# A change to a kernel

A Trainium2 kernel in raw Bass. Each change is traced through the code before it is run; then its result is given, and at the end why.

## The inputs

From the reference program:

~~~python
kernel_name = 'mk_seq_postln_d1_jaxref_r4_92e410'
~~~

The reference program's inputs, by name, type and shape:

~~~text
L0_attn_inputs: float32 [4, 2048, 256]
L0_attn_Wq: float32 [256, 256]
L0_attn_bq: float32 [256]
L0_attn_Wk: float32 [256, 256]
L0_attn_bk: float32 [256]
L0_attn_Wv: float32 [256, 256]
L0_attn_bv: float32 [256]
L0_attn_Wo: float32 [256, 256]
L0_attn_bo: float32 [256]
L0_ffn_w_gate: float32 [704, 256]
L0_ffn_w_up: float32 [704, 256]
L0_ffn_w_down: float32 [256, 704]
~~~

## The kernel

This version passes the check below. Parts that the changes do not touch are left out, as marked.

~~~python
import numpy as np
import concourse.bass as bass
from concourse import mybir
from contextlib import ExitStack
B, S, E = 4, 2048, 256
H, D = 16, 16
F = 704
TOK = B * S
P = 128
HG = 4
NG = H // HG
UNITS = B * NG
QC = 512
STEPS = UNITS * (S // QC)
KT = S // P
PARTS = 3
BIAS_ROWS = 2 * PARTS
# ... lines 18 to 21 left out
CHUNK = 512
CHUNKS = TOK // CHUNK
TILES = TOK // P
EPS = 1e-5
FP4_TIE = 1.0 - 2.0 ** -23
EXP_BITS = 0x7F800000
# ... lines 28 to 33 left out
def ring_order():
    order = []
    for g in range(KT):
        if g == CTX_GROUP:
            order.append(("ctx", 0))
        if g == MAXT_GROUP:
            order.append(("maxt", 0))
        order += [("score", HG * g + h) for h in range(HG)]
    return order
RING = ring_order()
# ... lines 44 to 78 stand in the diff
    with ExitStack() as ctx:
        sb = lambda n, s, d=f32: ctx.enter_context(nc.sbuf_tensor(n, s, d))
        sem = lambda n: ctx.enter_context(nc.semaphore(n))
        w = {n: sb(f"w{n}", [P, 2, E]) for n in "qkv"}
        bias = {n: sb(f"bias_{n}", [P, 2]) for n in "qk"}
        biasq4 = sb("biasq4", [P, 2])
        bv = sb("bv_all", [P, E])
        xT = [sb(f"xT{j}", [P, 2, CHUNK]) for j in range(2)]
        full = {n: sb(f"full_{n}", [P, 2, CHUNK]) for n in "qk"}
        rest = {n: sb(f"rest_{n}", [P, 2, CHUNK]) for n in "qk"}
# ... lines 89 to 95 stand in the diff
        wloaded, ffnw_loaded = sem("wloaded"), sem("ffnw_loaded")
        x_loaded = [sem(f"x_loaded{j}") for j in range(2)]
        proj = {n: sem(f"proj_{n}_done") for n in "qkv"}
        full_done = {n: sem(f"full_{n}_done") for n in "qk"}
        hi = {n: sem(f"hi_{n}_done") for n in "qk"}
        resid = {n: sem(f"resid_{n}_done") for n in "qk"}
        mid = {n: sem(f"mid_{n}_done") for n in "qk"}
        lo = {n: sem(f"lo_{n}_done") for n in "qk"}
        stored = {n: [sem(f"stored_{n}{j}") for j in range(2)] for n in "qk"}
        v_done = sem("v_done")
        bias_done = sem("bias_done")
        q_sems = [sem(f"wquant{i}") for i in range(8)]
# ... lines 108 to 126 stand in the diff
                for n in "qkv":
                    sp.dma_start(w[n][:], io[f"w{n}"].rearrange("(k p) n -> p k n", p=P)).then_inc(wloaded, 16)
                for n in "qk":
                    sp.dma_start(bias[n][:], io[f"b{n}"].rearrange("(m p) -> p m", p=P),
                                 allow_slow_non_contiguous=True).then_inc(wloaded, 16)
                xv = io["xT"].rearrange("(k p) t -> p k t", p=P)
                for j in range(2):
# ... lines 134 to 140 stand in the diff
                sp.dma_start(keep["ident"][:], io["ident"]).then_inc(ffnw_loaded, 16)
                sp.dma_start(keep["ident16"][:], io["ident16"]).then_inc(ffnw_loaded, 16)
                def chunk(v, j, last):
                    if not last:
                        sp.wait_ge(proj["v"], 2 * v + j + 1)
                        sp.dma_start(xT[j][:], xv[:, :, bass.ds((2 * v + j + 2) * CHUNK, CHUNK)]).then_inc(x_loaded[j], 16)
                    for n in "qk":
                        sp.wait_ge(lo[n], 2 * v + j + 1)
                        for m in range(2):
                            for g in range(2):
                                u = (v // 2) * NG + 2 * m + g
                                col = ((v % 2) * 2 + j) * CHUNK
                                sp.dma_start(
                                    dst[n][bass.ds(u, 1), :, :, bass.ds(col, CHUNK)].rearrange("u p r t -> r (u p) t"),
                                    parts[n][j][64 * g:64 * g + 64, :, m, :]).then_inc(stored[n][j], 16)
                with sp.Fori(0, CHUNKS // 2 - 1) as v:
                    for j in range(2):
                        chunk(v, j, False)
                for j in range(2):
                    chunk(CHUNKS // 2 - 1, j, True)
                for n in "qk":
                    for j in range(2):
                        sp.wait_ge(stored[n][j], STORES * (CHUNKS // 2))
            @block.tensor
            def _(pe):
                pe.wait_ge(wloaded, 6 * 16)
                def chunk(v, j, first):
                    c = 2 * v + j
                    pe.wait_ge(x_loaded[j], 16 * v + 16)
                    for n in "qk":
                        if not (first and j == 0):
                            pe.wait_ge(full_done[n], 2 * c)
                        for m in range(2):
                            for k in range(2):
                                mm = nc.tensor.matmul(bank[n][:, m * CHUNK:(m + 1) * CHUNK],
                                                      w[n][:, k, m * P:(m + 1) * P], xT[j][:, k, :],
                                                      start=k == 0, stop=k == 1)
                        mm.then_inc(proj[n], 1)
                    if not (first and j == 0):
                        pe.wait_ge(v_done, c)
                    for t in range(CHUNK // P):
                        for k in range(2):
                            mm = nc.tensor.matmul(bank["v"][:, t * E:(t + 1) * E], xT[j][:, k, t * P:(t + 1) * P],
                                                  w["v"][:, k, :], start=k == 0, stop=k == 1)
                    mm.then_inc(proj["v"], 1)
                for j in range(2):
                    chunk(0, j, True)
# ... lines 188 to 195 stand in the diff
                        mm = nc.tensor.transpose(tbank[0:cols, n % 2, i * rows:(i + 1) * rows], a, keep["ident"][0:rows, 0:rows])
                    mm.then_inc(wt_done, 1)
            @block.scalar
            def _(act):
                act.wait_ge(wloaded, 6 * 16)
                nc.scalar.mul(biasq4[:], bias["q"][:], 0.25).then_inc(bias_done, 1)
                act.wait_ge(bias_done, 1)
                use = {"q": (biasq4, 0.25), "k": (bias["k"], 1.0)}
                def chunk(v, j, first):
                    c = 2 * v + j
                    for n in "qk":
                        act.wait_ge(proj[n], c + 1)
                        if not (first and j == 0):
                            act.wait_ge(resid[n], c)
                            act.wait_ge(hi[n], c)
                        for m in range(2):
                            nc.scalar.activation(full[n][:, m, :], bank[n][:, m * CHUNK:(m + 1) * CHUNK], ACT.Identity,
                                                 bias=use[n][0][:, m:m + 1], scale=use[n][1]).then_inc(full_done[n], 1)
                        act.wait_ge(full_done[n], 2 * c + 2)
                        if not first:
                            act.wait_ge(stored[n][j], STORES * v)
                        nc.scalar.copy(parts[n][j][:, 0], full[n][:]).then_inc(hi[n], 1)
                    for n in "qk":
                        act.wait_ge(resid[n], c + 1)
                        nc.scalar.copy(parts[n][j][:, 1], rest[n][:]).then_inc(mid[n], 1)
                for j in range(2):
                    chunk(0, j, True)
# ... lines 223 to 229 stand in the diff
                        a = a.rearrange("p (c n) -> p c n", n=rows)
                    nc.scalar.copy(out, a).then_inc(wt_evac, 1)
            @block.vector
            def _(dve):
                dve.wait_ge(wloaded, 6 * 16)
                def chunk(v, j, first):
                    c = 2 * v + j
                    for n in "qk":
                        dve.wait_ge(hi[n], c + 1)
                        if not (first and j == 0):
                            dve.wait_ge(lo[n], c)
                        nc.vector.tensor_tensor(rest[n][:], full[n][:], parts[n][j][:, 0], ALU.subtract).then_inc(resid[n], 1)
                    dve.wait_ge(proj["v"], c + 1)
                    nc.vector.tensor_tensor(keep["v"][:, bass.ds(c * 4, 4), :],
                                            bank["v"][:].rearrange("p (t e) -> p t e", e=E),
                                            bv[:].unsqueeze(1).to_broadcast([P, 4, E]), ALU.add).then_inc(v_done, 1)
# ... lines 246 to 266 stand in the diff
    QT = QC // P
    with ExitStack() as ctx:
        sb = lambda n, s, d=f32: ctx.enter_context(nc.sbuf_tensor(n, s, d))
        ps = lambda n, s: ctx.enter_context(nc.psum_tensor(n, s, f32))
        sem = lambda n: ctx.enter_context(nc.semaphore(n))
# ... lines 272 to 301 left out
        def after(it, j):
            return (it, 1) if j == 0 else (it + 1, 0)
        LAST = STEPS // 2 - 1
        def registers(eng, name, n):
            return [eng.alloc_register(f"{name}{i}") for i in range(n)]
        def held(eng, reg, value, most):
            if isinstance(value, int):
                return value
            eng.reg_mov(reg, value)
            return eng.snap(reg, min_val=0, max_val=most)
        def over_steps(eng, body):
            for j in range(2):
                body(0, j, j == 0, False)
            with eng.Fori(1, LAST) as it:
# ... lines 316 to 319 left out
        with nc.Block() as block:
            @block.sync
            def _(sp):
                for par in range(2):
                    sp.dma_start(kst[6 * D:K_ALL, par * ROW:(par + 1) * ROW], io["krows"]).then_inc(loaded, 16)
                def load(u, par):
                    at = par * ROW
                    qsrc = scratch["q"][bass.ds(u, 1)].rearrange("u p (d h) t -> (u p d) (h t)", h=HG)
                    ksrc = scratch["k"][bass.ds(u, 1)].rearrange("u p (d h) t -> (u p d) (h t)", h=HG)
                    row = 0
                    for n in (3, 2, 1):
                        sp.dma_start(qst[row:row + n * D, bass.ds(at, ROW)], qsrc[0:n * D, :]).then_inc(loaded, 16)
                        row += n * D
                    sp.dma_start(qst[row:row + BIAS_ROWS, bass.ds(at, ROW)],
                                 io["qrows"][bass.ds(u % NG, 1)].rearrange("g r t -> (g r) t")).then_inc(loaded, 16)
                    row = 0
                    for part, n in enumerate((3, 2, 1)):
                        for _ in range(n):
                            sp.dma_start(kst[row:row + D, bass.ds(at, ROW)],
                                         ksrc[part * D:(part + 1) * D, :]).then_inc(loaded, 16)
                            row += D
                def store_max(it, j):
                    sp.wait_ge(m_evac, 2 * it + j + 1)
                    dst = qst[K_MAX:K_ALL, :].rearrange("r (a h t) -> r a h t", a=2, h=HG)
                    dst = dst[:, bass.ds(unit(it) % 2, 1), :, bass.ds(((it % 2) * 2 + j) * QC, QC)]
                    sp.dma_start(dst.rearrange("r a h t -> r (a h) t"), mrows[:, :]).then_inc(m_rows, 16)
                cdst = scratch["ctx"].rearrange("(b c t p) (g e) -> b c g p t e", b=B, c=S // QC, p=P, g=NG)
                def store_ctx(it, j):
                    sp.wait_ge(ctx_norm, 2 * it + j + 1)
                    d = cdst[bass.ds(unit(it) // NG, 1), bass.ds((it % 2) * 2 + j, 1), bass.ds(unit(it) % NG, 1)]
                    sp.dma_start(d.rearrange("b c g p t e -> p (b c g t) e"), ctxn[:]).then_inc(ctx_stored, 16)
                load(0, 0)
                store_max(0, 0)
                def four_steps(u, first, last):
                    if not last:
                        if not first:
                            sp.wait_ge(score, 4 * TICKS * u)
                        load(u + 1, (u + 1) % 2)
                    for i in range(4):
                        it, j = 2 * u + i // 2, i % 2
                        if not (first and i == 0):
                            store_ctx(*((it, 0) if j else (it - 1, 1)))
                        if not (last and i == 3):
                            store_max(*after(it, j))
                four_steps(0, True, False)
                with sp.Fori(1, UNITS - 1) as u:
# ... lines 366 to 368 left out
                sp.wait_ge(ctx_stored, 16 * STEPS)
            @block.gpsimd
            def _(pool):
# ... lines 372 to 375 left out
                def copy(it, j):
                    nc.gpsimd.tensor_tensor(vb[j][:, :, :, D:D + 1], ones[:], ones[:], ALU.mult).then_inc(ones_ready, 1)
                    u = unit(it)
                    src = keep["v"][:, bass.ds((u // NG) * KT, KT), bass.ds((u % NG) * (HG * D), HG * D)]
                    nc.gpsimd.tensor_copy(vb[j][:, :, :, 0:D], src.rearrange("p t (h d) -> p t h d", h=HG)).then_inc(v_ready, 1)
# ... lines 381 to 387 left out
            def _(pe):
                def max_slot(b, kb, n):
                    qt, h, half = n // (2 * HG), n // 2 % HG, n % 2
                    kb = kb + (h * S + half * 1024)
                    for i in range(2):
                        mm = nc.tensor.matmul(mbank[n % 2][:, i * 512:(i + 1) * 512],
                                              qst[0:K_MAX, bass.ds(b + (h * S + qt * P), P)],
                                              kst[0:K_MAX, bass.ds(kb + i * 512, 512)], start=True, stop=True)
                    mm.then_inc(mscore, 1)
                def max_transposes(step, bank):
                    pe.wait_ge(m_lo, step + 1)
                    out = ring[bank][:].bitcast(bf16)
                    for t in range(QT):
                        mm = nc.tensor.transpose(out[0:2 * HG, t * P:(t + 1) * P],
                                                 mparts[:, t].rearrange("p a h -> p (a h)"), keep["ident16"][:])
                    mm.then_inc(m_tr, 1)
                def pv_group(exps, step, j, g):
# ... lines 405 to 408 left out
                    for h in range(HG):
                        mm = nc.tensor.matmul(pvbank[32 * h:32 * h + 32, :], vb[j][:, g, h, :],
                                              probs[:, (HG * g + h) % (2 * HG), :], start=g == 0, stop=g == KT - 1)
                    mm.then_inc(pv, 1)
# ... lines 413 to 436 left out
                def step_body(it, j, first, last):
# ... lines 438 to 454 left out
                    for g in range(KT):
                        if g == CTX_GROUP and not first:
# ... lines 457 to 459 left out
                            for t in range(QT):
                                mm = nc.tensor.transpose(ring[n % 3][:, t * P:(t + 1) * P],
                                                         ctxT[:, t * P:(t + 1) * P], keep["ident"][:])
                            mm.then_inc(ctx_tr, 1)
# ... lines 464 to 469 left out
                        for h in range(HG):
# ... lines 471 to 477 left out
                            if h % 2 == 0:
# ... lines 479 to 482 left out
                                elif slot >= SLOTS and not no_second:
                                    pe.wait_ge(mslot, slots_done + (SLOTS + slot - 1))
                                    max_slot(queries2, keys2, slot - SLOTS)
                        if g:
                            if g == 1 and not first:
                                pe.wait_ge(ctx_copied, step)
                            pv_group(exps, step, j, g - 1)
                        elif not first:
# ... lines 491 to 497 left out
                for t in range(QT):
                    mm = nc.tensor.transpose(ring[n % 3][:, t * P:(t + 1) * P], ctxT[:, t * P:(t + 1) * P], keep["ident"][:])
                mm.then_inc(ctx_tr, 1)
            @block.scalar
            def _(act):
                def evacuate_max(step):
                    act.wait_ge(m_tr, step + 1)
                    nc.scalar.copy(mrows[:], ring[RING_AT["maxt", 0] % 3][:].bitcast(bf16)[0:2 * HG, 0:QC]).then_inc(m_evac, 1)
                def copy_ctx(step):
                    act.wait_ge(pv, KT * (step + 1))
                    nc.scalar.copy(ctxT[:], pvbank[:]).then_inc(ctx_copied, 1)
                evacuate_max(0)
                regs = registers(act, "act_base", 3)
                def step_body(it, j, first, last):
                    step = held(act, regs[0], 2 * it + j, STEPS)
                    scores = held(act, regs[1], TICKS * (2 * it + j), TICKS * STEPS)
                    groups = held(act, regs[2], KT * (2 * it + j), KT * STEPS)
                    act.get_value_cache().nocache = True
                    for t in range(TICKS):
                        g = t // HG
                        if t % HG == 0 and not (first and g < 2):
                            act.wait_ge(pv, groups + (g - 1))
                        if t == HG and not first:
# ... lines 521 to 530 left out
            def _(dve):
                def reduce_slot(slots, n):
                    dve.wait_ge(mscore, slots + (n + 1))
                    nc.vector.tensor_reduce(smax[:, n:n + 1], mbank[n % 2][:], axis=AX.X, op=ALU.max).then_inc(mslot, 1)
                def finish_max(slots, step):
# ... lines 536 to 538 left out
                    nc.vector.tensor_reduce(negm[:].rearrange("p t h -> p (t h)"), smax[:].rearrange("p (n a) -> p n a", a=2),
                                            axis=AX.X, op=ALU.max, negate=True).then_inc(m_neg, 1)
# ... lines 541 to 543 left out
                    nc.vector.tensor_tensor(mparts[:, :, 1, :], negm[:], mparts[:, :, 0, :], ALU.subtract).then_inc(m_lo, 1)
                def norm_ctx(step, first_store):
# ... lines 546 to 549 left out
                    nc.vector.reciprocal(rden[:], a[:, :, :, D]).then_inc(ctx_rden, 1)
                    dve.wait_ge(ctx_rden, step + 1)
                    nc.vector.tensor_tensor(ctxn[:].rearrange("p t (h d) -> p t h d", h=HG), a[:, :, :, 0:D],
                                            rden[:].unsqueeze(3).to_broadcast([P, QT, HG, D]), ALU.mult).then_inc(ctx_norm, 1)
# ... lines 554 to 560 left out
                def step_body(it, j, first, last):
# ... lines 562 to 567 left out
                    for n in range(EARLY, SLOTS):
                        if n == at and not first:
# ... lines 570 to 578 left out
def ffn_block(nc, io, keep, scratch):
    ACT, ALU, AX = mybir.ActivationFunctionType, mybir.AluOpType, mybir.AxisListType
    f32 = fp32()
    NB1, NB2 = E // 16, F // 16
    HT = 6
    with ExitStack() as ctx:
        sb = lambda n, s, d=f32: ctx.enter_context(nc.sbuf_tensor(n, s, d))
        ps = lambda n, s: ctx.enter_context(nc.psum_tensor(n, s, f32))
        sem = lambda n: ctx.enter_context(nc.semaphore(n))
        wo = sb("wo", [P, 2, E])
        bo = sb("bo_all", [P, E])
        mhalf = sb("minus_half", [P, 1])
        eps = sb("eps", [P, 1])
# ... lines 592 to 598 stand in the diff
        mv = [sb(f"mean_var{i}", [P, 2]) for i in range(2)]
        ve = [sb(f"var_eps{i}", [P, 1]) for i in range(2)]
        rstd = [sb(f"rstd{i}", [P, 1]) for i in range(2)]
        q1, t1, am1, sc1, rs1 = sb("q1", [P, E]), sb("t1", [P, E]), sb("am1", [P, NB1]), sb("sc1", [P, NB1]), sb("rs1", [P, NB1])
        q2, t2, am2, sc2, rs2 = sb("q2", [P, F]), sb("t2", [P, F]), sb("am2", [P, NB2]), sb("sc2", [P, NB2]), sb("rs2", [P, NB2])
        xq, hq = sb("xq", [P, E]), sb("hq", [P, F])
# ... lines 605 to 611 stand in the diff
        s = {n: sem(f"f_{n}") for n in names}
        s_q1 = [sem(f"f_q1_{i}") for i in range(8)]
        s_q2 = [sem(f"f_q2_{i}") for i in range(8)]
        in_loaded = [sem(f"f_in{i}") for i in range(4)]
        out_stored = [sem(f"f_out{i}") for i in range(2)]
# ... lines 617 to 628 stand in the diff
            n = 4 * v2 + j2
            if isinstance(v, int) and not 0 <= n < TILES:
                return None
            return n, v2, j2
        def positive(n):
            return not isinstance(n, int) or n > 0
        with nc.Block() as block:
            @block.sync
            def _(sp):
                sp.dma_start(wo[:], io["wo"].rearrange("(k p) n -> p k n", p=P)).then_inc(const, 16)
                sp.dma_start(bo[:], io["bo"].partition_broadcast(P)).then_inc(const, 16)
                def load(t):
                    n, v2, j2 = t
                    for dst, src in ((cx, scratch["ctx"]), (xn, io["x"])):
                        sp.dma_start(dst[:, j2, :], src[bass.ds(n * P, P), :]).then_inc(in_loaded[j2], 16)
# ... lines 644 to 650 stand in the diff
                        load(ahead)
                    if done:
                        n, v2, j2 = done
                        sp.wait_ge(s["out_done"], n + 1)
                        sp.dma_start(io["out"][bass.ds(n * P, P), :], ot[:, j2 % 2, :]).then_inc(out_stored[j2 % 2], 16)
                over_tiles(sp, body)
                for i in range(2):
                    sp.wait_ge(out_stored[i], 16 * (TILES // 2))
            @block.gpsimd
# ... lines 660 to 667 stand in the diff
                    pool.wait_ge(s[f"ve{i + 1}"], n + 1)
                    nc.gpsimd.tensor_tensor(rstd[i][:], ve[i][:], mhalf[:], ALU.pow).then_inc(s[f"rstd{i + 1}"], 1)
                def scale(out, q, sc, nb):
                    return nc.gpsimd.tensor_tensor(out[:].rearrange("p (b w) -> p b w", w=16), q[:].rearrange("p (b w) -> p b w", w=16),
                                                   sc[:].unsqueeze(2).to_broadcast([P, nb, 16]), ALU.mult)
# ... lines 673 to 680 stand in the diff
                        if positive(n):
                            pool.wait_ge(s["y1"], n)
                        nc.gpsimd.tensor_tensor(xb[:], xn[:, j2, :], bo[:], ALU.add).then_inc(s["xb_done"], 1)
                    if t := tile(v, j, 0):
                        pool.wait_ge(s_q1[7], t[0] + 1)
# ... lines 686 to 692 stand in the diff
                        scale(hq, q2, sc2, NB2).then_inc(s["hq_done"], 1)
                over_tiles(pool, body)
            @block.tensor
            def _(pe):
# ... lines 697 to 737 stand in the diff
                        mm.then_inc(s["hb_tr"], 1)
                    if t := tile(v, j, 1):
                        n = t[0]
                        pe.wait_ge(s["cT_done"], n + 1)
                        if positive(n):
                            pe.wait_ge(s["y1"], n)
# ... lines 744 to 750 stand in the diff
                        if positive(n):
                            pe.wait_ge(s["z1"], n)
                        for k in range(HT):
                            w = min(P, F - k * P)
# ... lines 755 to 787 stand in the diff
                    if here:
                        n = here[0]
# ... lines 790 to 830 stand in the diff
    scratch = {
        "q": nc.dram_tensor("q_parts", (UNITS, PARTS, D * HG, S), bf16, kind="Internal").ap(),
        "k": nc.dram_tensor("k_parts", (UNITS, PARTS, D * HG, S), bf16, kind="Internal").ap(),
        "ctx": nc.dram_tensor("context", (TOK, E), f32, kind="Internal").ap(),
    }
    with ExitStack() as ctx:
        sb = lambda n, s, d=f32: ctx.enter_context(nc.sbuf_tensor(n, s, d))
        keep = {"ident": sb("ident", [P, P]), "ident16": sb("ident16", [P, P], bf16),
                "gu": sb("gate_up_T", [P, 2, 2, F]), "down": sb("down_T", [P, 6, E])}
        with ExitStack() as vctx:
            keep["v"] = vctx.enter_context(nc.sbuf_tensor("v_all", [P, TOK // P, E], f32))
            project_block(nc, io, keep, scratch)
            attend_block(nc, io, keep, scratch)
        ffn_block(nc, io, keep, scratch)
# ... lines 845 to 847 left out
def shape_constants():
    x = (2.0 ** 8) ** (1.0 / H)
    rest, pieces = np.array([1.0 / x ** (i + 1) for i in range(H)], np.float32), []
    for _ in range(PARTS):
        piece = (bfloat16_bits(rest).astype(np.uint32) << 16).view(np.float32)
        pieces.append(piece)
        rest = rest - piece
    rows = np.stack(pieces + pieces).reshape(BIAS_ROWS, NG, HG, 1)
    qrows = np.broadcast_to(rows, (BIAS_ROWS, NG, HG, S)).transpose(1, 0, 2, 3).reshape(NG, BIAS_ROWS, ROW)
# ... lines 857 to 861 left out
    return {"qrows": bfloat16_bits(qrows), "krows": bfloat16_bits(krows), "ident": eye, "ident16": bfloat16_bits(eye)}
def kernel(**inputs):
# ... lines 864 to 866 left out
    x = a["inputs"].reshape(TOK, E)
    order = np.arange(E).reshape(NG, HG, D).transpose(0, 2, 1).reshape(-1)
    arrays = {
        "x": x, "xT": np.ascontiguousarray(x.T),
        "wq": np.ascontiguousarray(a["Wq"][:, order]), "wk": np.ascontiguousarray(a["Wk"][:, order]), "wv": a["Wv"],
# ... lines 872 to 876 left out
    io = {n: nc.dram_tensor(f"in_{n}", v.shape, mybir.dt.from_np(v.dtype), kind="ExternalInput").ap()
# ... lines 878 to 880 left out
    io["out"] = nc.dram_tensor("out", (TOK, E), fp32(), kind="ExternalOutput").ap()
    build(nc, io)
    r = run_bass_kernel_spmd(nc, [{f"in_{n}": v for n, v in arrays.items()}], core_ids=[0])
    return r.results[0]["out"].reshape(B, S, E)
~~~

## The check

Each version is built for the chip and then run in the instruction-level simulator with its race detector on. The run must end, and the outputs must be finite and agree with the reference within bounds. A version can fail by a data race, a semaphore race, a deadlock, NaN or inf, wrong values, a read of memory that it has not written, or a refusal by the build. The simulator fills memory that was never written with NaN and refuses most reads of bytes that still belong to an earlier tile.

## Change 1, to the kernel above

~~~diff
--- before.py
+++ after.py
@@ -44,35 +44,37 @@
 RING_AT = {what: n for n, what in enumerate(RING)}
 def fp32():
     return mybir.dt.float32
-def quantise(nc, dve, x, q, scale, tmp, nb, done, first, before_scale=None, before_q=None):
+def quantise(nc, dve, jobs):
     ALU, AX = mybir.AluOpType, mybir.AxisListType
     i32 = mybir.dt.int32
-    amax, rs, t = tmp
-    s_amax, s_scale, s_rs, s_xn, s_a, s_c, s_t, s_q = done
-    n = first + 1
-    x3 = x.rearrange("p (b w) -> p b w", w=16)
-    q3 = q.rearrange("p (b w) -> p b w", w=16)
-    nc.vector.tensor_reduce(amax, x3, axis=AX.X, op=ALU.max, apply_absolute_value=True).then_inc(s_amax, 1)
-    dve.wait_ge(s_amax, n)
-    if before_scale:
-        before_scale()
-    nc.vector.tensor_scalar(scale, amax, 1.0 / 6.0, 1e-12, ALU.mult, ALU.max).then_inc(s_scale, 1)
-    dve.wait_ge(s_scale, n)
-    nc.vector.reciprocal(rs, scale).then_inc(s_rs, 1)
-    dve.wait_ge(s_rs, n)
-    if before_q:
-        before_q()
-    shape = list(x3.shape)
-    nc.vector.scalar_tensor_tensor(q3, x3, FP4_TIE, rs.unsqueeze(2).to_broadcast(shape),
-                                   ALU.mult, ALU.mult).then_inc(s_xn, 1)
-    dve.wait_ge(s_xn, n)
-    nc.vector.tensor_scalar(t.bitcast(i32), q.bitcast(i32), EXP_BITS, None, ALU.bitwise_and).then_inc(s_a, 1)
-    dve.wait_ge(s_a, n)
-    nc.vector.tensor_scalar(t, t, 1.0, 1.5 * 2.0 ** 22, ALU.max, ALU.mult).then_inc(s_c, 1)
-    dve.wait_ge(s_c, n)
-    nc.vector.tensor_tensor(q, q, t, ALU.add).then_inc(s_t, 1)
-    dve.wait_ge(s_t, n)
-    nc.vector.tensor_tensor(q, q, t, ALU.subtract).then_inc(s_q, 1)
+    blocks = lambda a: a.rearrange("p (b w) -> p b w", w=16)
+    for x, q, scale, (amax, rs, c), done, n, ready, used, normed in jobs:
+        if ready is not None:
+            dve.wait_ge(ready, n + 1)
+        nc.vector.tensor_reduce(amax, blocks(x), axis=AX.X, op=ALU.max, apply_absolute_value=True).then_inc(done[0], 1)
+    for x, q, scale, (amax, rs, c), done, n, ready, used, normed in jobs:
+        dve.wait_ge(done[0], n + 1)
+        if used is not None:
+            dve.wait_ge(used, n)
+        nc.vector.tensor_scalar(scale, amax, 1.0 / 6.0, 1e-12, ALU.mult, ALU.max).then_inc(done[1], 1)
+    for x, q, scale, (amax, rs, c), done, n, ready, used, normed in jobs:
+        dve.wait_ge(done[1], n + 1)
+        nc.vector.reciprocal(rs, scale).then_inc(done[2], 1)
+    for x, q, scale, (amax, rs, c), done, n, ready, used, normed in sorted(jobs, key=lambda job: job[8] is not None):
+        if normed is None:
+            dve.wait_ge(done[2], n + 1)
+            nc.vector.scalar_tensor_tensor(blocks(q), blocks(x), FP4_TIE, rs.unsqueeze(2).to_broadcast(list(blocks(x).shape)),
+                                           ALU.mult, ALU.mult).then_inc(done[3], 1)
+            dve.wait_ge(done[3], n + 1)
+        else:
+            dve.wait_ge(normed, n + 1)
+        nc.vector.tensor_scalar(c.bitcast(i32), q.bitcast(i32), EXP_BITS, None, ALU.bitwise_and).then_inc(done[4], 1)
+        dve.wait_ge(done[4], n + 1)
+        nc.vector.tensor_scalar(c, c, 1.0, 1.5 * 2.0 ** 22, ALU.max, ALU.mult).then_inc(done[5], 1)
+        dve.wait_ge(done[5], n + 1)
+        nc.vector.tensor_tensor(q, q, c, ALU.add).then_inc(done[6], 1)
+        dve.wait_ge(done[6], n + 1)
+        nc.vector.tensor_tensor(q, q, c, ALU.subtract).then_inc(done[7], 1)
 def project_block(nc, io, keep, scratch):
     ACT, ALU = mybir.ActivationFunctionType, mybir.AluOpType
     f32, bf16 = fp32(), mybir.dt.bfloat16
@@ -89,7 +91,7 @@
         parts = {n: [sb(f"parts_{n}{j}", [P, PARTS, 2, CHUNK], bf16) for j in range(2)] for n in "qk"}
         bank = {n: ctx.enter_context(nc.psum_tensor(f"proj_{n}", [P, 2 * CHUNK], f32)) for n in "qkv"}
         tbank = ctx.enter_context(nc.psum_tensor("wt_bank", [P, 2, 512], f32))
-        wg = [sb(f"w_rows{n}", [88, 8 * E]) for n in range(2)]
+        wgu = sb("gate_up_rows", [88, 2 * 8 * E])
         wd = sb("wd_rows", [P, 2 * F])
         amax, wsc, wrs = (sb(n, [P, 44]) for n in ("w_amax", "w_scale", "w_rs"))
         wt, wq = sb("w_tmp", [P, F]), sb("w_q", [P, F])
@@ -108,19 +110,18 @@
         w_done, wt_done, wt_evac = sem("w_done"), sem("wt_done"), sem("wt_evac")
         STORES = 16 * 4
         dst = {"q": scratch["q"], "k": scratch["k"]}
-        slices = [(wg[n][:, s * 512:(s + 1) * 512], 88, 32) for n in range(2) for s in range(4)] \
-            + [(wd[:, c * F:(c + 1) * F], P, 44) for c in range(2)]
+        SLICES = [(88, 2 * 8 * E // 16 // 8), (P, 2 * F // 16 // 8)]
         groups = []
         for n in range(2):
             for k in range(2):
                 for half in range(2):
-                    src = [wg[n][:, j * E + k * P:j * E + (k + 1) * P] for j in range(4 * half, 4 * half + 4)]
-                    groups.append((src, 88, P, keep["gu"][:, k, n, half * 352:half * 352 + 352], 4 * n + 2 * half + 2))
+                    src = [wgu[:, (8 * n + i) * E + k * P:(8 * n + i) * E + (k + 1) * P] for i in range(4 * half, 4 * half + 4)]
+                    groups.append((src, 88, P, keep["gu"][:, k, n, half * 352:half * 352 + 352]))
         for c in range(2):
             src = [wd[:, c * F + k * P:c * F + (k + 1) * P] for k in range(5)]
-            groups.append((src[0:4], P, P, keep["down"][:, 0:4, c * P:(c + 1) * P], 9 + c))
-            groups.append((src[4:5], P, P, keep["down"][:, 4:5, c * P:(c + 1) * P], 9 + c))
-            groups.append(([wd[:, c * F + 5 * P:(c + 1) * F]], P, 64, keep["down"][0:64, 5:6, c * P:(c + 1) * P], 9 + c))
+            groups.append((src[0:4], P, P, keep["down"][:, 0:4, c * P:(c + 1) * P]))
+            groups.append((src[4:5], P, P, keep["down"][:, 4:5, c * P:(c + 1) * P]))
+            groups.append(([wd[:, c * F + 5 * P:(c + 1) * F]], P, 64, keep["down"][0:64, 5:6, c * P:(c + 1) * P]))
         with nc.Block() as block:
             @block.sync
             def _(sp):
@@ -134,7 +135,7 @@
                     sp.dma_start(xT[j][:], xv[:, :, j * CHUNK:(j + 1) * CHUNK]).then_inc(x_loaded[j], 16)
                 sp.dma_start(bv[:], io["bv"].partition_broadcast(P)).then_inc(wloaded, 16)
                 for n, name in enumerate(("wgate", "wup")):
-                    sp.dma_start(wg[n][:].rearrange("p (j k) -> p j k", j=8),
+                    sp.dma_start(wgu[:, n * 8 * E:(n + 1) * 8 * E].rearrange("p (j k) -> p j k", j=8),
                                  io[name].rearrange("(j p) k -> p j k", p=88)).then_inc(ffnw_loaded, 16)
                 sp.dma_start(wd[:].rearrange("p (c k) -> p c k", c=2),
                              io["wdown"].rearrange("(c p) k -> p c k", p=P)).then_inc(ffnw_loaded, 16)
@@ -188,8 +189,8 @@
                 with pe.Fori(1, CHUNKS // 2) as v:
                     for j in range(2):
                         chunk(v, j, False)
-                for n, (src, rows, cols, _, after) in enumerate(groups):
-                    pe.wait_ge(w_done, after)
+                for n, (src, rows, cols, _) in enumerate(groups):
+                    pe.wait_ge(w_done, CHUNKS)
                     if n >= 2:
                         pe.wait_ge(wt_evac, n - 1)
                     for i, a in enumerate(src):
@@ -223,7 +224,7 @@
                 with act.Fori(1, CHUNKS // 2) as v:
                     for j in range(2):
                         chunk(v, j, False)
-                for n, (src, rows, cols, out, _) in enumerate(groups):
+                for n, (src, rows, cols, out) in enumerate(groups):
                     act.wait_ge(wt_done, n + 1)
                     a = tbank[0:cols, n % 2, 0:len(src) * rows]
                     if len(out.shape) == 3:
@@ -246,21 +247,22 @@
                     for n in "qk":
                         dve.wait_ge(mid[n], c + 1)
                         nc.vector.tensor_tensor(parts[n][j][:, 2], rest[n][:], parts[n][j][:, 1], ALU.subtract).then_inc(lo[n], 1)
+                    rows, nb = SLICES[j]
+                    x = (wgu if j == 0 else wd)[:, bass.ds(v * (nb * 16), nb * 16)]
+                    q = wq[0:rows, 0:nb * 16]
+                    if first and j == 0:
+                        dve.wait_ge(ffnw_loaded, 5 * 16)
+                    quantise(nc, dve, [(x, q, wsc[0:rows, 0:nb], (amax[0:rows, 0:nb], wrs[0:rows, 0:nb], wt[0:rows, 0:nb * 16]),
+                                        q_sems, c, None, None if first and j == 0 else w_done, None)])
+                    dve.wait_ge(q_sems[7], c + 1)
+                    nc.vector.tensor_tensor(x.rearrange("p (b w) -> p b w", w=16), q.rearrange("p (b w) -> p b w", w=16),
+                                            wsc[0:rows, 0:nb].unsqueeze(2).to_broadcast([rows, nb, 16]),
+                                            ALU.mult).then_inc(w_done, 1)
                 for j in range(2):
                     chunk(0, j, True)
                 with dve.Fori(1, CHUNKS // 2) as v:
                     for j in range(2):
                         chunk(v, j, False)
-                dve.wait_ge(ffnw_loaded, 5 * 16)
-                for n, (x, rows, nb) in enumerate(slices):
-                    q = wq[0:rows, 0:nb * 16]
-                    quantise(nc, dve, x, q, wsc[0:rows, 0:nb],
-                             (amax[0:rows, 0:nb], wrs[0:rows, 0:nb], wt[0:rows, 0:nb * 16]), nb, q_sems, n,
-                             before_scale=(lambda: dve.wait_ge(w_done, n)) if n else None)
-                    dve.wait_ge(q_sems[7], n + 1)
-                    nc.vector.tensor_tensor(x.rearrange("p (b w) -> p b w", w=16), q.rearrange("p (b w) -> p b w", w=16),
-                                            wsc[0:rows, 0:nb].unsqueeze(2).to_broadcast([rows, nb, 16]),
-                                            ALU.mult).then_inc(w_done, 1)
 def attend_block(nc, io, keep, scratch):
     ACT, ALU, AX = mybir.ActivationFunctionType, mybir.AluOpType, mybir.AxisListType
     f32, bf16 = fp32(), mybir.dt.bfloat16
@@ -592,7 +594,9 @@
         cx = sb("ctx_in", [P, 4, E])
         xn = sb("x_in", [P, 4, E])
         cT, xqT, hqT = sb("cT", [P, 2 * P]), sb("xqT", [P, 2 * P]), sb("hqT", [P, HT * P])
-        xb, y, z = sb("xb", [P, E]), sb("y", [P, E]), sb("z", [P, E])
+        xb, y, z = sb("xb", [P, E]), sb("y", [P, E]), sb("z", [P, 2, E])
+        mone, tie = sb("minus_one", [P, 1]), sb("tie", [P, NB2])
+        nmean, nbias, rs2t = sb("nmean2", [P, 1]), sb("nbias2", [P, 1]), sb("rs2_tie", [P, NB2])
         x1 = sb("x1", [P, 4, E])
         ot = sb("out_tile", [P, 2, E])
         st = [sb(f"stats{i}", [P, 6]) for i in range(2)]
@@ -605,7 +609,7 @@
         sg, h = sb("silu_gate", [P, 2, F // 2]), sb("h", [P, F])
         G = ps("gu_bank", [P, 4, 512])
         HB, TB, OB, DB = ps("h_bank", [P, 512]), ps("t_bank", [P, 512]), ps("o_bank", [P, 512]), ps("d_bank", [P, 512])
-        names = """c_tr x_tr gu wo_mm ha_tr hb_tr down
+        names = """c_tr x_tr gu wo_mm rs2_tie xn2 nmean2 nbias2 ha_tr hb_tr down
                    cT_done xqT_done silu ha_done hb_done
                    xb_done ve1 ve2 rstd1 rstd2 xq_done hq_done
                    y1 st1 ag1 z1 st2 ag2 x1_done out_done h_done""".split()
@@ -617,12 +621,12 @@
         const = sem("f_const")
         mset = sem("f_mset")
         def over_tiles(eng, body):
-            for i in range(-1, 4):
+            for i in range(-2, 8):
                 body(i // 4, i % 4)
-            with eng.Fori(1, TILES // 4 - 1) as v:
+            with eng.Fori(2, TILES // 4 - 1) as v:
                 for j in range(4):
                     body(v, j)
-            for i in range(TILES - 4, TILES + 3):
+            for i in range(TILES - 4, TILES + 4):
                 body(i // 4, i % 4)
         def tile(v, j, off):
             v2, j2 = v + (j + off) // 4, (j + off) % 4
@@ -644,7 +648,7 @@
                 for n in range(4):
                     load((n, 0, n))
                 def body(v, j):
-                    here, ahead, done = tile(v, j, 0), tile(v, j, 4), tile(v, j, -3)
+                    here, ahead, done = tile(v, j, 0), tile(v, j, 4), tile(v, j, -4)
                     if here and ahead:
                         sp.wait_ge(s["c_tr"], here[0] + 1)
                         sp.wait_ge(s["xb_done"], here[0] + 1)
@@ -660,8 +664,10 @@
             def _(pool):
                 nc.gpsimd.memset(mhalf[:], -0.5).then_inc(mset, 1)
                 nc.gpsimd.memset(eps[:], EPS).then_inc(mset, 1)
+                nc.gpsimd.memset(mone[:], -1.0).then_inc(mset, 1)
+                nc.gpsimd.memset(tie[:], FP4_TIE).then_inc(mset, 1)
                 pool.wait_ge(const, 32)
-                pool.wait_ge(mset, 2)
+                pool.wait_ge(mset, 4)
                 def rsqrt(i, n):
                     pool.wait_ge(s[f"ag{i + 1}"], n + 1)
                     nc.gpsimd.tensor_tensor(ve[i][:], mv[i][:, 1:2], eps[:], ALU.add).then_inc(s[f"ve{i + 1}"], 1)
@@ -673,8 +679,20 @@
                 def body(v, j):
                     if t := tile(v, j, 0):
                         rsqrt(0, t[0])
-                    if t := tile(v, j, -3):
-                        rsqrt(1, t[0])
+                    if t := tile(v, j, -4):
+                        n = t[0]
+                        if positive(n):
+                            pool.wait_ge(s["out_done"], n)
+                        rsqrt(1, n)
+                        nc.gpsimd.tensor_tensor(nmean[:], mv[1][:, 0:1], mone[:], ALU.mult).then_inc(s["nmean2"], 1)
+                        pool.wait_ge(s["nmean2"], n + 1)
+                        nc.gpsimd.tensor_tensor(nbias[:], nmean[:], rstd[1][:], ALU.mult).then_inc(s["nbias2"], 1)
+                    if t := tile(v, j, -2):
+                        n = t[0]
+                        pool.wait_ge(s_q2[2], n + 1)
+                        nc.gpsimd.tensor_tensor(rs2t[:], rs2[:], tie[:], ALU.mult).then_inc(s["rs2_tie"], 1)
+                        pool.wait_ge(s["rs2_tie"], n + 1)
+                        scale(q2, h, rs2t, NB2).then_inc(s["xn2"], 1)
                     if t := tile(v, j, 1):
                         n, v2, j2 = t
                         pool.wait_ge(in_loaded[j2], 32 * (v2 + 1))
@@ -686,7 +704,7 @@
                         if positive(t[0]):
                             pool.wait_ge(s["x_tr"], t[0])
                         scale(xq, q1, sc1, NB1).then_inc(s["xq_done"], 1)
-                    if t := tile(v, j, -1):
+                    if t := tile(v, j, -2):
                         pool.wait_ge(s_q2[7], t[0] + 1)
                         if positive(t[0]):
                             pool.wait_ge(s["hb_tr"], t[0])
@@ -697,41 +715,16 @@
                 pe.wait_ge(const, 32)
                 ident = keep["ident"]
                 def body(v, j):
-                    if t := tile(v, j, 1):
-                        n, v2, j2 = t
-                        pe.wait_ge(in_loaded[j2], 32 * (v2 + 1))
-                        if positive(n - 3):
-                            pe.wait_ge(s["ha_done"], n - 3)
-                        for k in range(2):
-                            mm = nc.tensor.transpose(HB[:, k * P:(k + 1) * P], cx[:, j2, k * P:(k + 1) * P], ident[:])
-                        mm.then_inc(s["c_tr"], 1)
-                    if t := tile(v, j, -1):
-                        n = t[0]
-                        pe.wait_ge(s["xq_done"], n + 1)
-                        if positive(n - 1):
-                            pe.wait_ge(s["hb_done"], n - 1)
-                        for k in range(2):
-                            mm = nc.tensor.transpose(TB[:, k * P:(k + 1) * P], xq[:, k * P:(k + 1) * P], ident[:])
-                        mm.then_inc(s["x_tr"], 1)
-                        pe.wait_ge(s["xqT_done"], n + 1)
-                        if positive(n):
-                            pe.wait_ge(s["silu"], n)
-                            pe.wait_ge(s["h_done"], n)
-                        for half in range(4):
-                            for k in range(2):
-                                mm = nc.tensor.matmul(G[:, half, 0:F // 2], xqT[:, k * P:(k + 1) * P],
-                                                      keep["gu"][:, k, half // 2, (half % 2) * 352:(half % 2) * 352 + 352],
-                                                      start=k == 0, stop=k == 1)
-                        mm.then_inc(s["gu"], 1)
-                    if t := tile(v, j, -2):
+                    if t := tile(v, j, -3):
                         n = t[0]
                         pe.wait_ge(s["hq_done"], n + 1)
-                        ahead = tile(v, j, 1)
-                        if ahead:
+                        if ahead := tile(v, j, 1):
                             pe.wait_ge(s["cT_done"], ahead[0] + 1)
                         for k in range(3):
                             mm = nc.tensor.transpose(HB[:, k * P:(k + 1) * P], hq[:, k * P:(k + 1) * P], ident[:])
                         mm.then_inc(s["ha_tr"], 1)
+                        if ahead := tile(v, j, -2):
+                            pe.wait_ge(s["xqT_done"], ahead[0] + 1)
                         for k in range(3, HT):
                             w = min(P, F - k * P)
                             mm = nc.tensor.transpose(TB[0:w, (k - 3) * P:(k - 2) * P], hq[:, k * P:k * P + w], ident[:])
@@ -744,7 +737,27 @@
                         for k in range(2):
                             mm = nc.tensor.matmul(OB[:, 0:E], cT[:, k * P:(k + 1) * P], wo[:, k, :], start=k == 0, stop=k == 1)
                         mm.then_inc(s["wo_mm"], 1)
-                    if t := tile(v, j, -2):
+                    if t := tile(v, j, 2):
+                        n, v2, j2 = t
+                        pe.wait_ge(in_loaded[j2], 32 * (v2 + 1))
+                        if positive(n - 4):
+                            pe.wait_ge(s["ha_done"], n - 4)
+                        elif n > 0:
+                            pe.wait_ge(s["cT_done"], n)
+                        for k in range(2):
+                            mm = nc.tensor.transpose(HB[:, k * P:(k + 1) * P], cx[:, j2, k * P:(k + 1) * P], ident[:])
+                        mm.then_inc(s["c_tr"], 1)
+                    if t := tile(v, j, -1):
+                        n = t[0]
+                        pe.wait_ge(s["xq_done"], n + 1)
+                        if positive(n - 1):
+                            pe.wait_ge(s["hb_done"], n - 1)
+                        elif n > 0:
+                            pe.wait_ge(s["xqT_done"], n)
+                        for k in range(2):
+                            mm = nc.tensor.transpose(TB[:, k * P:(k + 1) * P], xq[:, k * P:(k + 1) * P], ident[:])
+                        mm.then_inc(s["x_tr"], 1)
+                    if t := tile(v, j, -3):
                         n = t[0]
                         pe.wait_ge(s["ha_done"], n + 1)
                         pe.wait_ge(s["hb_done"], n + 1)
@@ -755,33 +768,53 @@
                             mm = nc.tensor.matmul(DB[:, 0:E], hqT[0:w, k * P:(k + 1) * P], keep["down"][0:w, k, :],
                                                   start=k == 0, stop=k == HT - 1)
                         mm.then_inc(s["down"], 1)
+                    if t := tile(v, j, -1):
+                        n = t[0]
+                        pe.wait_ge(s["xqT_done"], n + 1)
+                        if positive(n):
+                            pe.wait_ge(s["silu"], n)
+                            pe.wait_ge(s["h_done"], n)
+                        for half in range(4):
+                            for k in range(2):
+                                mm = nc.tensor.matmul(G[:, half, 0:F // 2], xqT[:, k * P:(k + 1) * P],
+                                                      keep["gu"][:, k, half // 2, (half % 2) * 352:(half % 2) * 352 + 352],
+                                                      start=k == 0, stop=k == 1)
+                        mm.then_inc(s["gu"], 1)
                 over_tiles(pe, body)
             @block.scalar
             def _(act):
                 def body(v, j):
-                    if t := tile(v, j, 1):
+                    if t := tile(v, j, -3):
+                        act.wait_ge(s["ha_tr"], t[0] + 1)
+                        nc.scalar.copy(hqT[:, 0:3 * P], HB[:, 0:3 * P]).then_inc(s["ha_done"], 1)
+                        act.wait_ge(s["hb_tr"], t[0] + 1)
+                        nc.scalar.copy(hqT[:, 3 * P:5 * P], TB[:, 0:2 * P]).then_inc(s["hb_half"], 1)
+                        nc.scalar.copy(hqT[0:64, 5 * P:6 * P], TB[0:64, 2 * P:3 * P]).then_inc(s["hb_done"], 1)
+                    if t := tile(v, j, 2):
                         act.wait_ge(s["c_tr"], t[0] + 1)
                         nc.scalar.copy(cT[:], HB[:, 0:2 * P]).then_inc(s["cT_done"], 1)
                     if t := tile(v, j, -1):
                         act.wait_ge(s["x_tr"], t[0] + 1)
                         nc.scalar.copy(xqT[:], TB[:, 0:2 * P]).then_inc(s["xqT_done"], 1)
+                    if t := tile(v, j, -4):
+                        n, v2, j2 = t
+                        act.wait_ge(s["nbias2"], n + 1)
+                        if positive(2 * v2 + j2 // 2):
+                            act.wait_ge(out_stored[j2 % 2], 16 * (2 * v2 + j2 // 2))
+                        nc.scalar.activation(ot[:, j2 % 2, :], z[:, j2 % 2, :], ACT.Identity, bias=nbias[:],
+                                             scale=rstd[1][:]).then_inc(s["out_done"], 1)
+                    if t := tile(v, j, -1):
                         act.wait_ge(s["gu"], t[0] + 1)
                         nc.scalar.activation(sg[:], G[:, 0:2, 0:F // 2], ACT.Silu).then_inc(s["silu"], 1)
-                    if t := tile(v, j, -2):
-                        act.wait_ge(s["ha_tr"], t[0] + 1)
-                        nc.scalar.copy(hqT[:, 0:3 * P], HB[:, 0:3 * P]).then_inc(s["ha_done"], 1)
-                        act.wait_ge(s["hb_tr"], t[0] + 1)
-                        nc.scalar.copy(hqT[:, 3 * P:5 * P], TB[:, 0:2 * P]).then_inc(s["hb_half"], 1)
-                        nc.scalar.copy(hqT[0:64, 5 * P:6 * P], TB[0:64, 2 * P:3 * P]).then_inc(s["hb_done"], 1)
                 s["hb_half"] = sem("f_hb_half")
                 over_tiles(act, body)
             @block.vector
             def _(dve):
                 def body(v, j):
-                    here, gate, done = tile(v, j, 0), tile(v, j, -1), tile(v, j, -3)
+                    here, gate, done = tile(v, j, 0), tile(v, j, -2), tile(v, j, -4)
                     def stats(i, src, n):
                         dve.wait_ge(s["y1" if i == 0 else "z1"], n + 1)
-                        nc.vector.bn_stats(st[i][:], src[:]).then_inc(s[f"st{i + 1}"], 1)
+                        nc.vector.bn_stats(st[i][:], src).then_inc(s[f"st{i + 1}"], 1)
                         dve.wait_ge(s[f"st{i + 1}"], n + 1)
                     def aggregate(i):
                         nc.vector.bn_aggr(mv[i][:], st[i][:]).then_inc(s[f"ag{i + 1}"], 1)
@@ -790,41 +823,38 @@
                         dve.wait_ge(s["wo_mm"], n + 1)
                         dve.wait_ge(s["xb_done"], n + 1)
                         nc.vector.tensor_tensor(y[:], OB[:, 0:E], xb[:], ALU.add).then_inc(s["y1"], 1)
-                        stats(0, y, n)
+                        stats(0, y[:], n)
                     if done:
                         n, _, j2 = done
                         dve.wait_ge(s["down"], n + 1)
-                        if positive(n):
-                            dve.wait_ge(s["out_done"], n)
-                        nc.vector.tensor_tensor(z[:], DB[:, 0:E], x1[:, j2, :], ALU.add).then_inc(s["z1"], 1)
+                        if positive(n - 1):
+                            dve.wait_ge(s["out_done"], n - 1)
+                        nc.vector.tensor_tensor(z[:, j2 % 2, :], DB[:, 0:E], x1[:, j2, :], ALU.add).then_inc(s["z1"], 1)
                     if here:
                         aggregate(0)
                     if done:
-                        stats(1, z, n)
-                        if not here:
-                            aggregate(1)
+                        n, _, j2 = done
+                        if positive(n):
+                            dve.wait_ge(s["nmean2"], n)
+                        stats(1, z[:, j2 % 2, :], n)
+                    if gate:
+                        n = gate[0]
+                        dve.wait_ge(s["silu"], n + 1)
+                        nc.vector.tensor_tensor(h[:].rearrange("p (a n) -> p a n", a=2), sg[:], G[:, 2:4, 0:F // 2], ALU.mult).then_inc(s["h_done"], 1)
+                    if done:
+                        aggregate(1)
+                    jobs = []
                     if here:
                         n, _, j2 = here
                         dve.wait_ge(s["rstd1"], n + 1)
                         nc.vector.tensor_scalar(x1[:, j2, :], y[:], mv[0][:, 0:1], rstd[0][:], ALU.subtract, ALU.mult).then_inc(s["x1_done"], 1)
-                        if done:
-                            aggregate(1)
-                        dve.wait_ge(s["x1_done"], n + 1)
-                        free = (lambda: dve.wait_ge(s["xq_done"], n)) if positive(n) else None
-                        quantise(nc, dve, x1[:, j2, :], q1[:], sc1[:], (am1[:], rs1[:], t1[:]), NB1, s_q1, n, before_scale=free)
-                    if done:
-                        n, v2, j2 = done
-                        dve.wait_ge(s["rstd2"], n + 1)
-                        if positive(2 * v2 + j2 // 2):
-                            dve.wait_ge(out_stored[j2 % 2], 16 * (2 * v2 + j2 // 2))
-                        nc.vector.tensor_scalar(ot[:, j2 % 2, :], z[:], mv[1][:, 0:1], rstd[1][:], ALU.subtract, ALU.mult).then_inc(s["out_done"], 1)
+                        jobs.append((x1[:, j2, :], q1[:], sc1[:], (am1[:], rs1[:], t1[:]), s_q1, n,
+                                     s["x1_done"], s["xq_done"] if positive(n) else None, None))
                     if gate:
                         n = gate[0]
-                        dve.wait_ge(s["silu"], n + 1)
-                        nc.vector.tensor_tensor(h[:].rearrange("p (a n) -> p a n", a=2), sg[:], G[:, 2:4, 0:F // 2], ALU.mult).then_inc(s["h_done"], 1)
-                        dve.wait_ge(s["h_done"], n + 1)
-                        free = (lambda: dve.wait_ge(s["hq_done"], n)) if positive(n) else None
-                        quantise(nc, dve, h[:], q2[:], sc2[:], (am2[:], rs2[:], t2[:]), NB2, s_q2, n, before_scale=free)
+                        jobs.append((h[:], q2[:], sc2[:], (am2[:], rs2[:], t2[:]), s_q2, n,
+                                     s["h_done"], s["hq_done"] if positive(n) else None, s["xn2"]))
+                    quantise(nc, dve, jobs[::-1])
                 over_tiles(dve, body)
 def build(nc, io):
     f32, bf16 = fp32(), mybir.dt.bfloat16
~~~

### Trace

1. Hunks in order.
   - `quantise` takes a job list with eight `done` semaphores and `ready`, `used`, `normed`.
   - `wg` pair becomes `wgu` [88, 4096]; `SLICES`; `groups` lose their count.
   - Sync loads into `wgu`; PE waits `w_done` for `CHUNKS`; the ScalarE unpack follows.
   - Weight quantisation moves into VectorE `chunk`.
   - FFN: `z` gets two slots; `mone`, `tie`, `nmean`, `nbias`, `rs2t` are new; four semaphores are added.
   - `over_tiles` ranges widen; output moves to offset -4, hidden quantisation to -2, down to -3, `c_tr` to +2.
   - Pool computes nbias and q2; PE, ScalarE and VectorE bodies are reordered; ScalarE writes `ot`.

2. Weight slices. `SLICES` gives (88, 32) and (128, 11), so widths are 512 and 176. For v = 0, 3, 7 the `wgu` offsets are 0, 1536, 3584, ending at 4096. The `wd` offsets are 0, 528, 1232, ending at 1408. Everything is covered once and widths are multiples of 16. The loop has 8 trips of two, so `w_done` reaches 16 = `CHUNKS`, which PE awaits. Columns `(8 * n + i) * E` match the load at `n * 8 * E`.

3. Are the weights loaded before the first reduce? At c = 0 VectorE waits `ffnw_loaded` for 80. Five DMAs (gate, up, down, two identities) supply 80, all issued before Sync's `chunk`. Later chunks follow on the same queue, and PE reaches `ident` through `w_done`. No cycle arises.

4. Reuse of `wsc`, `wrs`, `wt`, `wq` at chunk c. `used` waits `w_done` for c before writing `wsc`, and the other three come later. `amax` is written earlier, but its last reader incremented `done[1]`, which was awaited. The next reduce reads a slice disjoint from the one being rewritten. Closed.

5. Tile coverage. i runs -2..7, then v = 2..14 gives 8..59, then 60..67. Offset +2 reaches tile 0 at i = -2; offset -4 reaches tile 63 at i = 67. In the loop +4 tops at 63 and -4 starts at 4, so the missing bounds test for register values is harmless.

6. HB bank. Body i on PE: ha_tr(i-3), wo_mm(i+1), c_tr(i+2). Before ha_tr, `cT_done` must be i+2, which drains tile i+1. Before c_tr of n = i+2, `ha_done` must be n-4 = i-2, which drains tile i-3. At i = 2, n = 4 there is no ha yet and the `elif` waits `cT_done` for 4. At i = 3 it waits `ha_done` 1. At i = 63 nothing is ahead; the prior writer ha(59) was drained by the down step's wait. Closed.

7. TB bank. hb_tr(i-3) waits `xqT_done` i-1, draining x_tr(i-2). x_tr(i-1) waits `hb_done` i-2. At i = 2 the `elif` waits `xqT_done` 1; at i = 3 it waits `hb_done` 1. At i = 66 the previous writer hb(62) was drained before down(62).

8. Does ScalarE overwrite `cT`, `xqT` or `hqT` while PE reads? c_tr(i+2) follows wo_mm(i+1), x_tr(i-1) follows gu(i-2), and ha_tr(i-3) follows down(i-4). The Trainium skill's TensorE page says matmuls complete in program order, so each increment covers the older reader.

9. Four slots of `x1`. Tile i and tile i-4 share a slot. VectorE forms z from `x1` first, and `stats` waits `z1` before the later `x1` write. `z` slot n%2 was last read by output n-2; the wait `out_done` n-1 covers it, and n = 0, 1 touch fresh slots.

10. Does nbias read `rstd[1]` before the pow lands? Pool waits only `nmean2`, not `rstd2`. nmean was issued after pow on Pool, whose queue is strict FIFO by the Trainium skill's PSUM page. The GPSIMD page adds that each core works its own partitions, starts N+1 only after finishing its share of N, and that completion needs all eight cores. A completed nmean therefore means pow finished; a reader on other cores' partitions is not involved. ScalarE gets `rstd[1]` and `nbias` through `nbias2`. Closed.

11. Overwriting those: Pool waits `out_done` n before rsqrt(1, n), so output n-1 has read `rstd[1]` and `nbias`. `mv[1]` is rewritten after VectorE waits `nmean2` n; both Pool reads precede that. `st[1]` has the same cover.

12. q2 now has two writing engines. Pool waits `s_q2[2]` n+1. VectorE reached that reciprocal after `h_done` n+1 and `hq_done` n, so `h` is complete and old `q2` was consumed. VectorE waits `xn2` n+1 before the bitwise step, which also protects `h`, `rs2`, `rs2t` from the next tile. `t2` follows through `hq_done`; `t1`, `q1`, `sc1` through `xq_done`.

13. Deadlock, middle body i, all earlier bodies done. V1 needs wo_mm(i) and xb(i), both from i-1. PE c_tr needs ha_done(i-3), from its own first part. PE gu(i-1) needs xqT(i-1), after c_tr and x_tr already issued, and h(i-2), whose silu is from i-1. Pool nbias(i-4) needs ag2(i-4), placed before VectorE's rstd1 wait; ag1(i) precedes too. VectorE's `xn2` wait needs Pool work that needs only its reciprocal; `sorted` puts the x1 job first and needs no unmet Pool value. Pool xq(i) and hq(i-2) follow. Output needs nbias(i-4). No cycle. At i = -2 and -1 only loads, c_tr, wo_mm(0) and xb(0) run; at 64..67 waits only drop out.

14. Store path: output n waits `out_stored` 16*(n//2) in its parity slot, with Sync storing after `out_done` n+1. Counts end at 16*32.

15. Values and legality. `z*rstd - mean*rstd` equals the old form within rounding. `h*(rs*tie)` differs from `(h*tie)*rs` by last bits, enough only for near-ties. Pool operands are all SBUF; a per-partition `scale` is allowed on ScalarE. Pool issues four memsets and waits 4. PSUM remains 8 banks; G banks 0-1 and 2-3 are read separately and gu waits both readers.

16. Nothing found fails. The riskiest new access is nbias reading `rstd[1]`, closed by `pool.wait_ge(s["nmean2"], n + 1)` with Pool's order. Unseen lines and register use in the longer loops leave a small remainder. The forecast is a pass.

Verdict before the run: it passes the check (chance of passing: 83 in 100).

### Result

The version passed the check.

## Why change 1 passed

A near version failed with a data race:

~~~text
RaceCondition: Single-core race (core 0)
WRITE(rstd1) without proper synchronization with prior op READ(rstd1) which is Activation instruction #4810, but this WRITE is only synchronized with Activation instructions through #4809.
Prior Instruction I-9953 : ACT Activation wait:S[f_out1]>=480 out=[dt.float32@out_tile_set+256:[[512, 128], [1, 256]]] in=[dt.float32@z_set+256:[[512, 128], [1, 256]], dt.float32@nbias2_set:[[1, 128], [1, 1]], dt.float32@rstd1_set:[[1, 128], [1, 1]], 0] func=ActivationFunctionType.Identity  update:S[f_out_done]++1
[cut]
~~~

From that version to this one:

~~~diff
--- before.py
+++ after.py
@@ -682,7 +682,7 @@
                     if t := tile(v, j, -4):
                         n = t[0]
-                        rsqrt(1, n)
                         if positive(n):
                             pool.wait_ge(s["out_done"], n)
+                        rsqrt(1, n)
                         nc.gpsimd.tensor_tensor(nmean[:], mv[1][:, 0:1], mone[:], ALU.mult).then_inc(s["nmean2"], 1)
                         pool.wait_ge(s["nmean2"], n + 1)
~~~

The tightest place is the reuse of `rstd[1]`. ScalarE now reads it as `scale=rstd[1][:]` while writing `ot`, and Pool rewrites it for the next tile. `pool.wait_ge(s["out_done"], n)` stands before `rsqrt(1, n)`, so output n-1 has finished before the pow writes.

The near version had that wait after `rsqrt(1, n)`. Its message names a WRITE of `rstd1` after a READ by Activation #4810, ordered only through #4809. The reader waits `S[f_out1]>=480`: 480 = 16 * 30 at odd parity gives output 61, so the write is likely the pow of tile 62.

The code explains why so late a tile was hit. In a middle body, `ag2` follows VectorE's wait on `silu`, and that Silu is issued on ScalarE after the previous output. In body 66 `gate` is tile 64, which does not exist, so that cover is gone. What remains is the chain `hb_done`, `down`, `z1`, `ag2`, which reaches the ScalarE copy just before output 61, likely #4809. The moved line covers all tiles.

The deciding rule, shown by the message and the code, is that an overwrite must be ordered after every earlier read on another engine. `nbias` was written after the wait in both versions.

On a chip. No chip run of this version is shown, and a pass in the simulator leaves that open.

The trace in hindsight. The forecast was right. Step 11 decided it: "Pool waits `out_done` n before rsqrt(1, n)", the line that the near version lacked at that place. Step 16 ranked the `nbias` read of `rstd[1]` above it.

Step 2 is false in "The loop has 8 trips of two": v = 0 is peeled and `dve.Fori(1, CHUNKS // 2)` makes 7 trips; the total of 16 stands. Step 13 is false in "only loads, c_tr, wo_mm(0) and xb(0) run": ScalarE also copies `cT` there, for tile 0 at i = -2 and tile 1 at i = -1.

The pass settles, for the simulator, the `nmean2` ordering doubt of step 10 and the near-tie rounding doubt of step 15. No step rested on left-out lines.

To carry over. When the last read of a reused buffer moves to another engine in a software pipeline, check that the wait on that read precedes every write of the next tile, and test it in the tail bodies, where skipped stages remove orderings that covered the middle.
